# A change to a kernel

A Trainium2 kernel in raw Bass. Each change is traced through the code before it is run; then its result is given, and at the end why.

## The inputs

From the reference program:

~~~python
kernel_name = 'mk_seq_preln_d1_jaxref_r4_9e9750'
~~~

The reference program's inputs, by name, type and shape:

~~~text
L0_attn_X: float32 [2, 2048, 256]
L0_attn_Wq: float32 [256, 256]
L0_attn_Wv: float32 [256, 256]
L0_attn_q_norm_w: float32 [16, 16]
L0_attn_v_norm_w: float32 [16, 16]
L0_ffn_Wg: float32 [256, 32]
L0_ffn_W1: float32 [32, 256, 128]
L0_ffn_W2: float32 [32, 128, 256]
L0_ffn_W3: float32 [32, 256, 128]
L0_ffn_Ws1: float32 [256, 256]
L0_ffn_Ws2: float32 [256, 256]
L0_ffn_Ws3: float32 [256, 256]
~~~

## The kernel

This version passes the check below. Parts that the changes do not touch are left out, as marked.

~~~python
from contextlib import ExitStack
import concourse.bass as bass
from concourse import mybir
F32 = mybir.dt.float32
BF16 = mybir.dt.bfloat16
I32 = mybir.dt.int32
U32 = mybir.dt.uint32
ALU = mybir.AluOpType
ACT = mybir.ActivationFunctionType
AX_X = mybir.AxisListType.X
P = 128
LN_EPS = 1e-5
RMS_EPS = 1e-8
TOP_K = 4
CAP_FACTOR = 4
class Tile:
    def __init__(self, t, ring, turn=None):
        self.t, self.ring = t, ring
        self.b = ring % 2
        self.turn = turn
def pipelined(eng, n, unroll, lead, depth, step, before_loop=None):
    def peeled(i):
        def tile_of(skew):
            return Tile(i - skew, (i - skew) % 4, i // unroll) if 0 <= i - skew < n else None
        step(tile_of)
    for i in range(n + depth):
        if i == lead and before_loop is not None:
            before_loop()
        peeled(i)
def wait(eng, sem, count, most=None):
    if isinstance(count, int):
        if count <= 0:
            return
        if most is not None:
            count = min(count, most)
    eng.wait_ge(sem, count)
def wait_at_ends(eng, sem, count, most=None):
    if isinstance(count, int):
        wait(eng, sem, count, most)
def build(nc, X, Wq, Wv, q_norm_w, v_norm_w, Wg, W1, W2, W3, Ws1, Ws2, Ws3, out):
    B, L, D = X.shape
    H, d = q_norm_w.shape
    E = Wg.shape[1]
    F = W1.shape[2]
    FS = Ws1.shape[1]
    T = B * L
    NT = T // P
    NTB = L // P
    KC = D // P
    FC = FS // P
    PAIRS = T * TOP_K
    CAP = CAP_FACTOR * PAIRS // E
    NBE = T // P
    NB = E * NBE
    NJ = PAIRS // P + E
    HG = P // d
    NP_ = H // 2
    TG = 512
    NG = T // TG
    assert D == 256 and d == 16 and F == 128 and FS == 256 and E == 32
    ctx = ExitStack()
    with ctx:
        def sb(name, shape, dt=F32):
            return ctx.enter_context(nc.sbuf_tensor(name, shape, dt))
        def pb(name):
            return ctx.enter_context(nc.psum_tensor(name, [P, 512], F32))
        def sem(name):
            return ctx.enter_context(nc.semaphore(name))
        xn2_rows = nc.dram_tensor("xn2_rows", [T, D], F32).ap()
        lists = nc.dram_tensor("lists", [(NB + 1) * P, 1], F32).ap()
        y_rows = nc.dram_tensor("y_rows", [NJ * P, D], F32).ap()
# ... lines 72 to 79 left out
        ws2 = sb("ws2", [P, FC, D])
        ident = sb("ident", [P, P])
        tri = sb("tri", [P, P])
        keep = sb("keep", [P, NT + 2])
# ... lines 84 to 140 left out
        def part(width):
            cut[0] += width
            assert cut[0] <= E * D
            return arena[:, cut[0] - width:cut[0]]
# ... lines 145 to 150 left out
        xn = part(512).rearrange("p (b c) -> p b c", b=2)
        xnT = part(512).rearrange("p (b g m) -> p b g m", b=2, g=2)
        oT = part(512).rearrange("p (b g l) -> p b g l", b=2, g=2)
        xn2 = part(512).rearrange("p (b c) -> p b c", b=2)
        x2T = part(512).rearrange("p (b g l) -> p b g l", b=2, g=2)
        wqv = part(KC * 512).rearrange("p (k c) -> p k c", k=KC)
        wq_in = s_sb.rearrange("p j g r l -> p (j g r l)")[:, 0:512].rearrange("p (k c) -> p k c", k=2)
        wv_in = s_sb.rearrange("p j g r l -> p (j g r l)")[:, 512:1024].rearrange("p (k c) -> p k c", k=2)
# ... lines 159 to 197 left out
        inside = sb("inside", [P, NT * TOP_K])
        pT0, pT1, pQV, pO = pb("pT0"), pb("pT1"), pb("pQV"), pb("pO")
        pS = [pb(f"pS{j}") for j in range(4)]
        names = """var1_done var2_done ln_done guess_done msq_done gg_done mgg_done fac_done x_first x_rest w_in wc_in wg_in consts_pool consts_dve wt_ps wt_done
            stats1 mean1 rstd1 xn_done xnT_ps xnT_done qv_ps sq_done ss_done rms_done qn_done v_done
            qT_ps qm_done qT_done scores_ps masked state_ps raw_done state_done o_ps oT_done
            ot_ps x2_done stats2 mean2 rstd2 xn2_done x2T_ps x2T_done logits_ps
            lg_done max_done nmx_done exp_done rin_done prob_done top_done ix_done ixf_done oh_done mask_done
            mcum_done rank_ps place_done placed_done pos_done pos_kept pid_done lists_padded
# ... lines 207 to 209 left out
        S = {n: sem(n) for n in names}
# ... lines 211 to 218 left out
        POOL_CONSTS = 27
        def settled(eng, sem, count):
            wait(eng, sem, count)
            if not isinstance(count, int):
                eng.sem_inc(passed[eng.engine], 1)
        block = ctx.enter_context(nc.Block())
        @block.sync
        def _(sp):
# ... lines 227 to 244 left out
            def step(tile_of):
                if (a := tile_of(3)) is not None:
                    wait(sp, S["xn2_done"], a.t + 1)
                    sp.dma_start(xn2_rows.rearrange("(t p) c -> t p c", p=P)[bass.ds(a.t, 1)].rearrange("a p c -> (a p) c"),
                                 xn2[:, a.b, :]).then_inc(stored[a.b], 16)
            pipelined(sp, NT, 2, lead_a, 5, step)
            sp.wait_ge(S["o_ps"], NT)
            sp.wait_ge(S["ot_ps"], NT)
            sp.wait_ge(S["logits_ps"], NT)
            for b in range(2):
                sp.wait_ge(stored[b], 16 * NT // 2)
            sp.dma_start(w2[:], W2.rearrange("e p c -> p e c")).then_inc(S["w2_in"], 16)
            def store_step(tile_of):
                if (a := tile_of(7)) is not None:
                    wait(sp, S["y_done"], a.t + 1)
                    sp.dma_start(y_rows.rearrange("(t p) c -> t p c", p=P)[bass.ds(a.t, 1)].rearrange("a p c -> (a p) c"),
                                 y[:, a.ring, :]).then_inc(put[a.ring], 16)
            pipelined(sp, NJ, 4, lead_b, 8, store_step)
            def out_step(tile_of):
                if (a := tile_of(0)) is not None:
                    wait(sp, S["summed"], a.t + 1)
                    sp.dma_start(out_tiles[bass.ds(a.t, 1)].rearrange("a p c -> (a p) c"),
                                 xall[:, bass.ds(a.t, 1), :].rearrange("p a c -> p (a c)")).then_inc(final[a.b], 16)
# ... lines 268 to 271 left out
        def _(pool):
            def pool_wait(sem, count):
                settled(pool, sem, count)
            pool.memset(pad, float(PAIRS)).then_inc(S["consts_pool"], 1)
            c = [1]
            def chain(ins):
                c[0] += 1
                ins.then_inc(S["consts_pool"], 1)
                pool.wait_ge(S["consts_pool"], c[0])
            chain(pool.memset(ident[:], 0.0))
            chain(pool.affine_select(out=ident[:], in_=ident[:], compare_op=ALU.not_equal, fill=1.0, base=0,
                                     pattern=[[-1, P]], channel_multiplier=1))
            chain(pool.memset(tri[:], 1.0))
# ... lines 285 to 313 left out
            def scatter(a, k):
                pool.indirect_dma_start(out=lists, out_offset=bass.IndirectOffsetOnAxis(ap=posi[:, a.b, k:k + 1], axis=0),
                                        in_=pid[:, a.b, k:k + 1], in_offset=None).then_inc(scattered[a.b], 16)
            def step(tile_of):
                if (a := tile_of(0)) is not None:
                    pool_wait(S["mean1"], a.t + 1)
                    pool_wait(S["xn_done"], a.t - 1)
                    pool.tensor_scalar(var1[:], mv1[:, a.b, 1:2], LN_EPS, None, ALU.add).then_inc(S["var1_done"], 1)
                    pool_wait(S["var1_done"], a.t + 1)
                    pool.tensor_tensor(rs1[:, a.b:a.b + 1], var1[:], minus_half[:], ALU.pow
                                       ).then_inc(S["rstd1"], 1)
                if (a := tile_of(6)) is not None:
                    pool_wait(scattered[a.b], (a.t - a.b) * 32)
                    pool.tensor_copy(pid[:, a.b, :], pair_all[:, bass.ds(a.t, 1), :].rearrange("p a k -> p (a k)")
                                     ).then_inc(S["pid_done"], 1)
                    pool_wait(S["pid_done"], a.t + 1)
                    pool_wait(S["pos_done"], a.t + 1)
                    scatter(a, 0)
                    scatter(a, 1)
                if (a := tile_of(4)) is not None:
                    pool_wait(S["mean2"], a.t + 1)
                    pool_wait(S["xn2_done"], a.t - 1)
                    pool.tensor_scalar(var2[:], mv2[:, a.b, 1:2], LN_EPS, None, ALU.add).then_inc(S["var2_done"], 1)
                    pool_wait(S["var2_done"], a.t + 1)
                    pool.tensor_tensor(rs2[:, a.b:a.b + 1], var2[:], minus_half[:], ALU.pow
                                       ).then_inc(S["rstd2"], 1)
                if (a := tile_of(1)) is not None:
                    pool_wait(S["guess_done"], a.t + 1)
                    pool_wait(S["v_done"], a.t - 1)
                    pool.tensor_scalar(msq[:], ss[:, a.b, :], RMS_EPS, None, ALU.add).then_inc(S["msq_done"], 1)
                    pool.tensor_tensor(gg[:], guess[:], guess[:], ALU.mult).then_inc(S["gg_done"], 1)
                    pool_wait(S["msq_done"], a.t + 1)
                    pool_wait(S["gg_done"], a.t + 1)
                    pool.tensor_tensor(mgg[:], msq[:], gg[:], ALU.mult).then_inc(S["mgg_done"], 1)
                    pool_wait(S["mgg_done"], a.t + 1)
                    pool.tensor_scalar(fac[:], mgg[:], -0.5, 1.5, ALU.mult, ALU.add).then_inc(S["fac_done"], 1)
                    pool_wait(S["fac_done"], a.t + 1)
                    pool.tensor_tensor(rr[:, a.b, :], guess[:], fac[:], ALU.mult).then_inc(S["rms_done"], 1)
                if (a := tile_of(6)) is not None:
                    scatter(a, 2)
                    scatter(a, 3)
                if (a := tile_of(2)) is not None:
                    for j in range(2):
                        pool_wait(S["s_copied"], 2 * a.t + j + 1)
                        v = s_sb[:, j].rearrange("p g r l -> p (g r) l")
                        pool.affine_select(out=v, in_=v, compare_op=ALU.is_ge, fill=0.0, base=0,
                                           pattern=[[0, 4], [1, P]], channel_multiplier=-1).then_inc(S["masked_pool"], 1)
# ... lines 361 to 369 left out
            def expert_step(tile_of):
                if (a := tile_of(1)) is not None:
                    pool_wait(S["xT_ps"], a.t - 3)
                    pool_wait(S["bcopy"], a.t + 1)
                    pool.indirect_dma_start(out=xg[:, a.ring, :], out_offset=None, in_=xn2_rows,
                                            in_offset=bass.IndirectOffsetOnAxis(ap=tok_b[:, a.ring:a.ring + 1], axis=0)
                                            ).then_inc(gathered[a.ring], 16)
# ... lines 377 to 380 left out
            def rows_step(tile_of):
                if (a := tile_of(0)) is not None:
                    pool_wait(S["summed"], a.t - 3)
                    pool_wait(S["rcopy"], a.t + 1)
                    for k in range(TOP_K):
                        pool.indirect_dma_start(out=rows[:, a.ring, k, :], out_offset=None, in_=y_rows,
                                                in_offset=bass.IndirectOffsetOnAxis(ap=row_b[:, a.ring, k:k + 1], axis=0)
                                                ).then_inc(rows_in[a.ring], 16)
            pipelined(pool, NT, 4, 4, 0, rows_step)
        @block.scalar
        def _(act):
            for k in range(KC):
                act.wait_ge(S["wt_ps"], k + 1)
                act.copy(wqv[:, k, :], (pT0, pT1)[k][:]).then_inc(S["wt_done"], 1)
            def copy_scores(a, j):
                wait(act, S["scores_ps"], 4 * a.t + j + 1)
                wait(act, S["o_ps"], a.t)
                act.copy(s_sb[:, j].rearrange("p g r l -> p (g r l)"), pS[j][:]).then_inc(S["s_copied"], 1)
            def step(tile_of):
                if (a := tile_of(5)) is not None:
                    wait(act, S["nmx_done"], a.t + 1)
                    wait(act, S["prob_done"], a.t - 1)
                    act.activation(ex[:, a.b, :], lg[:, a.b, :], ACT.Exp, bias=nmx[:, a.b:a.b + 1], scale=1.0,
                                   accum_out=se[:, a.b:a.b + 1]).then_inc(S["exp_done"], 1)
                if (a := tile_of(1)) is not None:
                    wait(act, S["qv_ps"], a.t + 1)
                    wait(act, S["ss_done"], a.t)
                    act.activation(sq, pQV[:], ACT.Square, scale=float(d) ** -0.5).then_inc(S["sq_done"], 1)
                if (a := tile_of(2)) is not None:
                    wait(act, S["qT_ps"], a.t + 1)
                    wait(act, S["scores_ps"], 4 * a.t)
                    for r in range(2):
                        for g in range(KC):
                            last = act.activation(qm[:, r, g, :], pT1[:, g * P:(g + 1) * P], ACT.Copy,
                                                  scale=mwq[:, r, g:g + 1])
                    last.then_inc(S["qm_done"], 1)
                if (a := tile_of(1)) is not None:
                    wait(act, S["ss_done"], a.t + 1)
                    act.activation(lnm[:], ss[:, a.b, :], ACT.Ln, bias=eps_col[:]).then_inc(S["ln_done"], 1)
                    wait(act, S["ln_done"], a.t + 1)
                    wait(act, S["rms_done"], a.t)
                    act.activation(guess[:], lnm[:], ACT.Exp, scale=-0.5).then_inc(S["guess_done"], 1)
                if (a := tile_of(3)) is not None:
                    wait(act, S["o_ps"], a.t + 1)
                    wait(act, S["ot_ps"], a.t - 1)
                    for g in range(KC):
                        last = act.activation(oT[:, a.b, g, :], pO[:, g * P:(g + 1) * P], ACT.Copy, scale=wvc[:, g:g + 1])
                    last.then_inc(S["oT_done"], 1)
                if (a := tile_of(2)) is not None:
                    wait(act, S["o_ps"], a.t)
                    act.copy(qT, pT1[:, 0:D].rearrange("p (g m) -> p g m", g=KC)).then_inc(S["qT_done"], 1)
                if (a := tile_of(4)) is not None:
                    wait(act, S["x2T_ps"], a.t + 1)
                    wait(act, S["logits_ps"], a.t - 1)
                    src = pT0[:, 0:D].rearrange("p (g m) -> p g m", g=KC)
                    act.copy(x2T[:, a.b], src)
                    act.copy(x2T_all[:].rearrange("p k (t l) -> p k t l", l=P)[:, :, bass.ds(a.t, 1), :].rearrange("p k a l -> p k (a l)"),
                             src).then_inc(S["x2T_done"], 1)
                if (a := tile_of(2)) is not None:
                    copy_scores(a, 0)
                if (a := tile_of(0)) is not None:
                    wait(act, S["xnT_ps"], a.t + 1)
                    wait(act, S["qv_ps"], a.t - 1)
                    wait(act, S["scores_ps"], 4 * (a.t - 1))
                    act.copy(xnT[:, a.b], pT0[:, 0:D].rearrange("p (g m) -> p g m", g=KC)).then_inc(S["xnT_done"], 1)
                if (a := tile_of(2)) is not None:
                    copy_scores(a, 1)
                if (a := tile_of(5)) is not None:
                    wait(act, S["rank_ps"], a.t + 1)
                    wait(act, S["placed_done"], a.t)
                    act.copy(rk[:], pT1[:, 0:E]).then_inc(S["rk_done"], 1)
                if (a := tile_of(4)) is not None:
                    wait(act, S["logits_ps"], a.t + 1)
                    wait(act, S["nmx_done"], a.t - 1)
                    wait(act, S["exp_done"], a.t - 1)
                    act.copy(lg[:, a.b, :], pO[:, 0:E]).then_inc(S["lg_done"], 1)
            act.wait_ge(S["wc_in"], 64)
            act.wait_ge(S["consts_pool"], POOL_CONSTS)
            act.wait_ge(S["consts_dve"], 8)
            act.preload_act_table_set("natural_log_exp_and_others")
            pipelined(act, NT, 2, lead_a, 6, step)
            act.preload_act_table(ACT.Silu)
            def expert_step(tile_of):
                if (a := tile_of(4)) is not None:
                    wait(act, S["xT_ps"], a.t + 1)
                    wait(act, S["hb_ps"], a.t - 1)
                    act.copy(xgT[:, a.b], pT0[:, 0:D].rearrange("p (g m) -> p g m", g=KC)).then_inc(S["xT_done"], 1)
                if (a := tile_of(5)) is not None:
                    wait(act, S["hb_ps"], a.t + 1)
                    wait(act, S["ge_done"], a.t - 1)
                    act.activation(sge[:, a.b, :], pS[a.b][:, 0:F], ACT.Silu).then_inc(S["sge_done"], 1)
                if (a := tile_of(7)) is not None:
                    wait(act, S["y_ps"], a.t + 1)
                    wait(act, put[a.ring], (a.t - a.ring) * 4)
                    act.copy(y[:, a.ring, :], pS[2 + a.b][:, 0:D]).then_inc(S["y_done"], 1)
            pipelined(act, NJ, 4, lead_b, 8, expert_step)
            for b in range(4):
                act.wait_ge(put[b], 16 * NJ // 4)
            def shared_step(tile_of):
                if (a := tile_of(0)) is not None:
                    for m in range(FC):
                        wait(act, S["h_ps"], FC * a.t + m + 1)
                        wait(act, S["gsh_done"], FC * (a.t - 1) + m + 1)
                        act.activation(sg[:, m, :], pS[2 * m][:], ACT.Silu).then_inc(S["silu_done"], 1)
            pipelined(act, NG, 2, 2, 1, shared_step)
        @block.tensor
        def _(pe):
            pe.wait_ge(S["w_in"], 32)
            pe.wait_ge(S["consts_pool"], POOL_CONSTS)
            for k in range(KC):
                for n, w in enumerate((wq_in, wv_in)):
                    for o in range(KC):
                        at = n * D + o * P
                        last = pe.transpose((pT0, pT1)[k][:, at:at + P], w[:, o, k * P:(k + 1) * P], ident[:])
                last.then_inc(S["wt_ps"], 1)
            pe.wait_ge(S["wt_done"], KC)
            pe.wait_ge(S["consts_dve"], 5)
            pe.wait_ge(S["wg_in"], 16)
            def step(tile_of):
                if (a := tile_of(1)) is not None:
                    wait(pe, S["xnT_done"], a.t + 1)
                    wait(pe, S["v_done"], a.t)
                    for k in range(KC):
                        last = pe.matmul(pQV[:], xnT[:, a.b, k, :], wqv[:, k, :], start=(k == 0), stop=(k == KC - 1))
                    last.then_inc(S["qv_ps"], 1)
                if (a := tile_of(4)) is not None:
                    wait(pe, S["oT_done"], a.t + 1)
                    wait(pe, S["masked"], 2 * a.t + 4, 2 * NT)
                    wait_at_ends(pe, S["x2_done"], a.t)
                    for g in range(KC):
                        last = pe.transpose(pS[3][:, g * P:(g + 1) * P], oT[:, a.b, g, :], ident[:])
                    last.then_inc(S["ot_ps"], 1)
                if (a := tile_of(2)) is not None:
                    wait(pe, S["qn_done"], a.t + 1)
                    wait(pe, S["rk_done"], a.t - 3)
                    wait(pe, S["qT_done"], a.t)
                    for g in range(KC):
                        last = pe.transpose(pT1[:, g * P:(g + 1) * P], qn[:, a.b, g * P:(g + 1) * P], ident[:])
                    last.then_inc(S["qT_ps"], 1)
                if (a := tile_of(3)) is not None:
                    wait(pe, S["qT_done"], a.t + 1)
                    wait(pe, S["state_done"], a.t)
                    wait(pe, S["lg_done"], a.t - 1)
                    wait_at_ends(pe, S["oT_done"], a.t)
                    wait(pe, S["masked"], 2 * a.t + 2)
                    wait(pe, S["masked_pool"], 2 * a.t + 2)
                    for g in range(KC):
                        pe.matmul(pO[:, g * P:(g + 1) * P], w_bd[:, a.b, g * P:(g + 1) * P], qT[:, g, :],
                                  start=(g == 0), stop=False, skip_group_check=True)
                    for g in range(KC):
                        for r in range(2):
                            for j in range(4):
                                last = pe.matmul(pO[32 * j:32 * j + 32, g * P:(g + 1) * P],
                                                 vp[:, a.b, 4 * g + j, r:r + 2, :], s_sb[:, j, g, r, :],
                                                 start=False, stop=(r == 1), skip_group_check=True)
                    last.then_inc(S["o_ps"], 1)
                if (a := tile_of(2)) is not None:
                    wait(pe, S["v_done"], a.t + 1)
                    wait_at_ends(pe, S["raw_done"], a.t)
                    wait_at_ends(pe, S["x2T_done"], a.t - 2)
                    for g in range(KC):
                        last = pe.matmul(pT0[:, g * P:(g + 1) * P], xn[:, a.b, g * P:(g + 1) * P],
                                         vp[:, a.b, 4 * g:4 * g + 4, 0:3:2, :], start=True, stop=True)
                    last.then_inc(S["state_ps"], 1)
                    wait(pe, S["qm_done"], a.t + 1)
                    wait(pe, S["x2_done"], a.t - 1)
                    wait_at_ends(pe, S["masked"], 2 * a.t)
                    wait_at_ends(pe, S["s_copied"], 2 * a.t)
                for g, j in ((g, j) for g in range(KC) for j in range(4)):
                    if (a := tile_of(2)) is not None:
                        last = pe.matmul(pS[j][:, g * 256:(g + 1) * 256], xnT[32 * j:32 * j + 32, a.b, g, :],
                                         qm[32 * j:32 * j + 32, :, g, :], start=(g == 0), stop=True,
                                         skip_group_check=True)
                        if g == KC - 1:
                            last.then_inc(S["scores_ps"], 1)
                    if (g, j) == (KC - 1, 1) and (a := tile_of(4)) is not None:
                        wait(pe, S["xn2_done"], a.t + 1)
                        wait(pe, S["raw_done"], a.t + 3, NT)
                        wait_at_ends(pe, S["x2T_done"], a.t)
                        for c in range(KC):
                            last = pe.transpose(pT0[:, c * P:(c + 1) * P], xn2[:, a.b, c * P:(c + 1) * P], ident[:])
                        last.then_inc(S["x2T_ps"], 1)
                if (a := tile_of(5)) is not None:
                    wait(pe, S["mask_done"], a.t + 1)
                    wait(pe, S["mcum_done"], a.t)
                    wait(pe, S["qT_done"], a.t + 4, NT)
                    wait_at_ends(pe, S["rk_done"], a.t)
                    pe.matmul(pT1[:, 0:E], tri_bf[:], mask[:, a.b, :], start=True, stop=False)
                    pe.matmul(pT1[:, 0:E], ones_bf[:], mcum[:, a.b, :], start=False, stop=True).then_inc(S["rank_ps"], 1)
                if (a := tile_of(0)) is not None:
                    wait(pe, S["xn_done"], a.t + 1)
                    wait(pe, S["x2T_done"], a.t - 3)
                    wait_at_ends(pe, S["raw_done"], a.t - 1)
                    for g in range(KC):
                        last = pe.transpose(pT0[:, g * P:(g + 1) * P], xn[:, a.b, g * P:(g + 1) * P], ident[:])
                    last.then_inc(S["xnT_ps"], 1)
                if (a := tile_of(4)) is not None:
                    wait(pe, S["x2T_done"], a.t + 1)
                    wait(pe, S["oT_done"], a.t + 2, NT)
                    wait_at_ends(pe, S["lg_done"], a.t)
                    for k in range(KC):
                        last = pe.matmul(pO[:, 0:E], x2T[:, a.b, k, :], wg[:, k, :], start=(k == 0), stop=(k == KC - 1))
                    last.then_inc(S["logits_ps"], 1)
            pipelined(pe, NT, 2, lead_a, 6, step)
            pe.wait_ge(S["mcum_done"], NT)
            pe.wait_ge(S["rk_done"], NT)
            pe.matmul(pT1[:, 0:E], ones_bf[:], mcum[:, NT % 2, :], start=True, stop=True).then_inc(S["cnt_ps"], 1)
            pe.wait_ge(S["tab_blk"], 1)
            for n in range(2):
                last = pe.matmul(pT1[0:1, n * P:(n + 1) * P], ejc[:, n:n + 1], ident[:], start=True, stop=True)
            last.then_inc(S["erow_ps"], 1)
            pe.wait_ge(S["tab_lj_in"], 32)
            pe.transpose(pT0[:, 0:P], lj[:, 0, :], ident[:])
            pe.transpose(pT0[:, P:NJ], lj[0:NJ - P, 1, :], ident[0:NJ - P, 0:NJ - P]).then_inc(S["tab_ps"], 1)
            pe.wait_ge(S["tab_done"], 1)
            pe.wait_ge(S["erow_done"], 1)
            pe.wait_ge(S["w13_in"], 16 * 2 * KC)
            pe.wait_ge(S["w2_in"], 16)
            pe.wait_ge(S["masked"], 2 * NT)
            number = [pe.alloc_register(f"expert{n}") for n in range(4)]
            def load_number(a):
                pe.reg_load(number[a.ring], erow[0:1, bass.ds(a.t, 1)])
            def expert_of(a):
                return nc.s_assert_within(pe.snap(number[a.ring]), 0, E - 1, skip_runtime_bounds_check_because="the table holds experts 0 .. E-1 only")
            def expert_step(tile_of):
                if (a := tile_of(4)) is not None:
                    wait(pe, gathered[a.ring], (a.t - a.ring) * 4 + 16)
                    wait(pe, S["xT_done"], a.t)
                    for g in range(KC):
                        last = pe.transpose(pT0[:, g * P:(g + 1) * P], xg[:, a.ring, g * P:(g + 1) * P], ident[:])
                    last.then_inc(S["xT_ps"], 1)
                if (a := tile_of(5)) is not None:
                    e = expert_of(a)
                    wait(pe, S["xT_done"], a.t + 1)
                    wait(pe, S["ge_done"], a.t - 1)
                    for k in range(KC):
                        last = pe.matmul(pS[a.b][:, 0:2 * F], xgT[:, a.b, k, :],
                                         w13[:, bass.ds(e, 1), k, :, :].rearrange("p a n f -> p (a n f)"),
                                         start=(k == 0), stop=(k == KC - 1))
                    last.then_inc(S["hb_ps"], 1)
                if (a := tile_of(4)) is not None:
                    load_number(a)
                if (a := tile_of(6)) is not None:
                    wait(pe, S["ge_done"], a.t + 1)
                    wait(pe, S["gT_done"], a.t)
                    pe.transpose(pT1[:, 0:P], ge[:, a.b, :], ident[:]).then_inc(S["gT_ps"], 1)
                if (a := tile_of(7)) is not None:
                    e = expert_of(a)
                    wait(pe, S["gT_done"], a.t + 1)
                    wait(pe, S["y_done"], a.t - 1)
                    pe.matmul(pS[2 + a.b][:, 0:D], geT[:, a.b, :],
                              w2[:, bass.ds(e, 1), :].rearrange("p a c -> p (a c)"), start=True, stop=True
                              ).then_inc(S["y_ps"], 1)
            pipelined(pe, NJ, 4, lead_b, 8, expert_step)
            pe.wait_ge(S["y_done"], NJ)
            pe.wait_ge(S["ws_in"], 48)
            def shared_step(tile_of):
                if (a := tile_of(0)) is not None:
                    for m in range(FC):
                        wait(pe, S["gsh_done"], FC * (a.t - 1) + m + 1)
                        for n in range(2):
                            for k in range(KC):
                                last = pe.matmul(pS[2 * m + n][:], ws13[:, k, n, m * P:(m + 1) * P],
                                                 x2T_all[:, k, bass.ds(a.t * TG, TG)], start=(k == 0), stop=(k == KC - 1))
                        last.then_inc(S["h_ps"], 1)
                if (a := tile_of(1)) is not None:
                    wait(pe, S["gsh_done"], FC * (a.t + 1))
                    for q in range(TG // P):
                        wait(pe, S["z_done"], 4 * a.t + q - 1)
                        for m in range(FC):
                            last = pe.matmul((pQV, pO)[q % 2][:, 0:D], gsh[:, a.b, m, q * P:(q + 1) * P], ws2[:, m, :],
                                             start=(m == 0), stop=(m == FC - 1))
                        last.then_inc(S["z_ps"], 1)
            pipelined(pe, NG, 2, 4, 1, shared_step)
        @block.vector
        def _(dve):
            dve.wait_ge(S["consts_pool"], POOL_CONSTS)
            dve.wait_ge(S["wc_in"], 64)
            c = [0]
            def chain(ins):
                c[0] += 1
                ins.then_inc(S["consts_dve"], 1)
                dve.wait_ge(S["consts_dve"], c[0])
            chain(dve.tensor_scalar(par_i[:], par_i[:], 4, 1, ALU.logical_shift_right, ALU.bitwise_and))
            chain(dve.tensor_copy(par_f[:, 1:2], par_i[:]))
            chain(dve.tensor_scalar(par_f[:, 0:1], par_f[:, 1:2], -1.0, 1.0, ALU.mult, ALU.add))
            chain(dve.tensor_copy(eidx[:], eidx_i[:]))
            chain(dve.tensor_copy(pair_all[:].rearrange("p t k -> p (t k)"), pair_i[:]))
            chain(dve.tensor_scalar(ebase[:], eidx[:, 0:E], float(T), None, ALU.mult))
            for r in range(2):
                chain(dve.tensor_scalar(mwq[:, r, :], wqc[:], par_f[:, r:r + 1], None, ALU.mult))
            for g in range(KC):
                chain(dve.tensor_scalar(head_mask[:, g, :], head_mask[:, g, :], wqc[:, g:g + 1], None, ALU.mult))
            chain(dve.tensor_copy(jc[:], jc_i[:]))
            def x_tile(a):
                return xall[:, bass.ds(a.t, 1), :].rearrange("p a c -> p (a c)")
            def step(tile_of):
                a0, a1, a2, a4, a5, a6 = (tile_of(s) for s in (0, 1, 2, 4, 5, 6))
                if a0 is not None:
                    dve.bn_stats(st[:], x_tile(a0)).then_inc(S["stats1"], 1)
                if a6 is not None:
                    wait(dve, S["rk_done"], a6.t + 1)
                    dve.tensor_tensor(place[:], rk[:], ebase[:], ALU.add).then_inc(S["placed_done"], 1)
                if a5 is not None:
                    settled(dve, S["lg_done"], a5.t + 1)
                    dve.max(m8[:], lg[:, a5.b, :]).then_inc(S["max_done"], 1)
                if a0 is not None:
                    settled(dve, S["stats1"], a0.t + 1)
                    dve.bn_aggr(mv1[:, a0.b, :], st[:]).then_inc(S["mean1"], 1)
                if a6 is not None:
                    wait(dve, S["placed_done"], a6.t + 1)
                    dve.tensor_tensor(ohr[:], oh[:], place[:].unsqueeze(1).to_broadcast([P, TOP_K, E]), ALU.mult
                                      ).then_inc(S["place_done"], 1)
                if a5 is not None:
                    wait(dve, S["max_done"], a5.t + 1)
                    wait(dve, S["exp_done"], a5.t - 1)
                    dve.tensor_scalar(nmx[:, a5.b:a5.b + 1], m8[:, 0:1], -1.0, None, ALU.mult).then_inc(S["nmx_done"], 1)
                if a6 is not None:
                    wait(dve, S["place_done"], a6.t + 1)
                    dve.tensor_reduce(pos[:], ohr[:], AX_X, ALU.add).then_inc(S["pos_kept"], 1)
                if a6 is not None:
                    wait(dve, S["pos_kept"], a6.t + 1)
                    wait(dve, scattered[a6.b], (a6.t - a6.b) * 32)
                    dve.tensor_copy(posi[:, a6.b, :], pos[:]).then_inc(S["pos_done"], 1)
                    dve.tensor_copy(posi_all[:, bass.ds(a6.t, 1), :].rearrange("p a k -> p (a k)"), pos[:])
                if a5 is not None:
                    t1 = a5.t + 1
                    wait(dve, S["exp_done"], t1)
                    dve.reciprocal(rin[:], se[:, a5.b:a5.b + 1]).then_inc(S["rin_done"], 1)
                if a4 is not None:
                    wait(dve, S["ot_ps"], a4.t + 1)
                    dve.tensor_tensor(x_tile(a4), x_tile(a4), pS[3][:, 0:D], ALU.add).then_inc(S["x2_done"], 1)
                if a5 is not None:
                    wait(dve, S["rin_done"], t1)
                    dve.tensor_scalar(prob[:], ex[:, a5.b, :], rin[:], None, ALU.mult).then_inc(S["prob_done"], 1)
                if a4 is not None:
                    settled(dve, S["x2_done"], a4.t + 1)
                    dve.bn_stats(st2[:], x_tile(a4)).then_inc(S["stats2"], 1)
                if a1 is not None:
                    wait(dve, S["sq_done"], a1.t + 1)
                    wait(dve, S["rms_done"], a1.t - 1)
                    dve.tensor_reduce(ss[:, a1.b, :], sq.rearrange("p (h e) -> p h e", e=d), AX_X, ALU.add
                                      ).then_inc(S["ss_done"], 1)
                if a5 is not None:
                    settled(dve, S["prob_done"], t1)
                    dve.max(t8[:], prob[:]).then_inc(S["top_done"], 1)
                if a4 is not None:
                    settled(dve, S["stats2"], a4.t + 1)
                    dve.bn_aggr(mv2[:, a4.b, :], st2[:]).then_inc(S["mean2"], 1)
                if a5 is not None:
                    settled(dve, S["top_done"], t1)
                    dve.max_index(ix[:], t8[:], prob[:]).then_inc(S["ix_done"], 1)
                    dve.tensor_copy(wts[:, bass.ds(a5.t, 1), :].rearrange("p a k -> p (a k)"), t8[:, 0:TOP_K])
                if a5 is not None:
                    wait(dve, S["ix_done"], t1)
                    dve.tensor_copy(ixf[:], ix[:, 0:TOP_K]).then_inc(S["ixf_done"], 1)
                if a2 is not None:
                    wait(dve, S["state_ps"], a2.t + 1)
                    dve.scalar_tensor_tensor(out=w_raw[:], in0=w_raw[:], scalar=keep[:, bass.ds(a2.t, 1)], in1=pT0[:, 0:D],
                                             op0=ALU.mult, op1=ALU.add).then_inc(S["raw_done"], 1)
                if a5 is not None:
                    wait(dve, S["ixf_done"], t1)
                    dve.tensor_tensor(oh[:], eidx[:, 0:E].unsqueeze(1).to_broadcast([P, TOP_K, E]),
                                      ixf[:].unsqueeze(2).to_broadcast([P, TOP_K, E]), ALU.is_equal).then_inc(S["oh_done"], 1)
                if a2 is not None:
                    wait(dve, S["raw_done"], a2.t + 1)
                    wait(dve, S["o_ps"], a2.t)
                    dve.scalar_tensor_tensor(out=w_bd[:, 1 - a2.b, :], in0=w_raw[:], scalar=keep[:, bass.ds(a2.t + 1, 1)],
                                             in1=head_mask[:].rearrange("p g c -> p (g c)"), op0=ALU.mult, op1=ALU.mult
                                             ).then_inc(S["state_done"], 1)
                if a5 is not None:
                    wait(dve, S["oh_done"], t1)
                    with nc.allow_low_precision("0 and 1 are exact"):
                        dve.tensor_reduce(mask[:, a5.b, :], oh[:].rearrange("p k e -> p e k"), AX_X, ALU.add
                                          ).then_inc(S["mask_done"], 1)
                if a0 is not None:
                    wait(dve, S["rstd1"], a0.t + 1)
                    wait(dve, S["state_ps"], a0.t - 1)
                    dve.tensor_scalar(xn[:, a0.b, :], x_tile(a0), mv1[:, a0.b, 0:1], rs1[:, a0.b:a0.b + 1],
                                      ALU.subtract, ALU.mult).then_inc(S["xn_done"], 1)
                if a4 is not None:
                    wait(dve, S["rstd2"], a4.t + 1)
                    wait(dve, S["x2T_ps"], a4.t - 1)
                    wait(dve, stored[a4.b], (a4.t - a4.b) * 8)
                    dve.tensor_scalar(xn2[:, a4.b, :], x_tile(a4), mv2[:, a4.b, 0:1], rs2[:, a4.b:a4.b + 1],
                                      ALU.subtract, ALU.mult).then_inc(S["xn2_done"], 1)
                if a5 is not None:
                    wait(dve, S["mask_done"], t1)
                    wait(dve, S["rank_ps"], a5.t)
                    dve.tensor_tensor(mcum[:, 1 - a5.b, :], mcum[:, a5.b, :], mask[:, a5.b, :], ALU.add
                                      ).then_inc(S["mcum_done"], 1)
                if a1 is not None:
                    wait(dve, S["rms_done"], a1.t + 1)
                    wait(dve, S["qT_ps"], a1.t - 1)
                    dve.tensor_tensor(qn[:, a1.b, :].rearrange("p (h e) -> p h e", e=d), pQV[:, 0:D].rearrange("p (h e) -> p h e", e=d),
                                      rr[:, a1.b, 0:H].unsqueeze(2).to_broadcast([P, H, d]), ALU.mult).then_inc(S["qn_done"], 1)
                    wait(dve, S["o_ps"], a1.t - 1)
                    dve.tensor_tensor(vp[:, a1.b, :, 0:3:2, :], pQV[:, D:2 * D].rearrange("p (n r e) -> p n r e", r=2, e=d),
                                      rr[:, a1.b, H:2 * H].rearrange("p (n r) -> p n r", r=2).unsqueeze(3).to_broadcast([P, NP_, 2, d]),
                                      ALU.mult).then_inc(S["v_done"], 1)
                if a2 is not None:
                    for j in (2, 3):
                        wait(dve, S["scores_ps"], 4 * a2.t + j + 1)
                        wait(dve, S["o_ps"], a2.t)
                        dve.tensor_tensor(s_sb[:, j].rearrange("p g r l -> p (g r) l"), pS[j][:].rearrange("p (n l) -> p n l", l=P),
                                          tri[:].unsqueeze(1).to_broadcast([P, 4, P]), ALU.mult).then_inc(S["masked"], 1)
            dve.wait_ge(S["x_first"], 16)
            pipelined(dve, NT, 2, lead_a, 6, step, lambda: dve.wait_ge(S["x_rest"], 16))
            r = [0]
            def tab(ins):
                r[0] += 1
                ins.then_inc(S["tabs"], 1)
                dve.wait_ge(S["tabs"], r[0])
            dve.wait_ge(S["cnt_ps"], 1)
            tab(dve.tensor_scalar(cnt_i[:], pT1[:, 0:E], float(P - 1), None, ALU.add))
            tab(dve.tensor_scalar(nt_i[:], cnt_i[:], 7, None, ALU.logical_shift_right))
            tab(dve.tensor_copy(ntf[:], nt_i[:]))
            tab(dve.tensor_tensor_scan(endt[:], ones_f[:], ntf[:], 0.0, ALU.mult, ALU.add))
            for n in range(2):
                tab(dve.tensor_scalar(behind[:, n, :], endt[:], jc[:, n:n + 1], None, ALU.is_le))
            tab(dve.tensor_reduce(ej[:], behind[:], AX_X, ALU.add))
            tab(dve.tensor_tensor(bnt[:], behind[:], ntf[:].unsqueeze(1).to_broadcast([P, 2, E]), ALU.mult))
            tab(dve.tensor_reduce(stj[:], bnt[:], AX_X, ALU.add))
            tab(dve.tensor_tensor(jrel[:], jc[:], stj[:], ALU.subtract))
            tab(dve.scalar_tensor_tensor(out=blk[:], in0=ej[:], scalar=float(NBE), in1=jrel[:], op0=ALU.mult, op1=ALU.add))
            tab(dve.tensor_scalar(blk_i[:], blk[:], float(NB), None, ALU.min))
            tab(dve.tensor_scalar(ejc[:], ej[:], float(E - 1), None, ALU.min))
            dve.tensor_copy(jrel[:], jc[:]).then_inc(S["tab_blk"], 1)
            flat_w = wts[:].rearrange("p t k -> p (t k)")
            tab(dve.tensor_scalar(rank_i[:], posi_all[:].rearrange("p t k -> p (t k)"), T - 1, None, ALU.bitwise_and))
            tab(dve.tensor_scalar(inside[:], rank_i[:], float(CAP), None, ALU.is_lt))
            tab(dve.tensor_tensor(flat_w, flat_w, inside[:], ALU.mult))
            tab(dve.memset(shift[:], 0.0))
            tab(dve.tensor_tensor(shift[:, 0:E], endt[:], ntf[:], ALU.subtract))
            tab(dve.scalar_tensor_tensor(out=shift[:, 0:E], in0=shift[:, 0:E], scalar=float(P), in1=ebase[:], op0=ALU.mult,
                                         op1=ALU.subtract))
            flat_pos = posi_all[:].rearrange("p t k -> p (t k)")
            tab(dve.tensor_scalar(place_e[:], flat_pos, T.bit_length() - 1, None, ALU.logical_shift_right))
            tab(dve.tensor_copy(place_ef[:], place_e[:]))
            tab(dve.tensor_copy(rowf[:], flat_pos))
            dve.wait_ge(S["erow_ps"], 1)
            dve.tensor_copy(erow[:], pT1[0:1, 0:256]).then_inc(S["erow_done"], 1)
            dve.wait_ge(S["tab_ps"], 1)
            tab(dve.tensor_copy(slot_i[:], pT0[:, 0:NJ]))
            tab(dve.tensor_scalar(tok_i[:], slot_i[:], 2, None, ALU.logical_shift_right))
            tab(dve.tensor_scalar(tok_i[:], tok_i[:], float(T - 1), None, ALU.min))
            dve.engine_nop().then_inc(S["tab_done"], 1)
            def expert_step(tile_of):
# ... lines 829 to 832 left out
                if (a := tile_of(0)) is not None and a.ring == 2:
                    wait(dve, S["moved_done"], a.turn + 1)
                    dve.tensor_tensor(rowf[:], rowf[:], moved[:], ALU.add).then_inc(S["row_tab"], 1)
                if (a := tile_of(0)) is not None:
                    wait(dve, gathered[a.ring], (a.t - a.ring) * 4)
                    dve.tensor_copy(tok_b[:, a.ring:a.ring + 1], tok_i[:, bass.ds(a.t, 1)]).then_inc(S["bcopy"], 1)
                if (a := tile_of(6)) is not None:
                    wait(dve, S["gT_ps"], a.t + 1)
                    wait(dve, S["y_ps"], a.t - 1)
                    dve.tensor_copy(geT[:, a.b, :], pT1[:, 0:P]).then_inc(S["gT_done"], 1)
                if (a := tile_of(5)) is not None:
                    wait(dve, S["sge_done"], a.t + 1)
                    wait(dve, S["gT_ps"], a.t - 1)
                    dve.tensor_tensor(ge[:, a.b, :], sge[:, a.b, :], pS[a.b][:, F:2 * F], ALU.mult).then_inc(S["ge_done"], 1)
            pipelined(dve, NJ, 4, lead_b, 8, expert_step)
            tab(dve.tensor_copy(row_i[:].rearrange("p t k -> p (t k)"), rowf[:]))
            QT_ = TG // P
            for t in range(QT_):
                dve.tensor_copy(row_b[:, t, :], row_i[:, t, :]).then_inc(S["rcopy"], 1)
            def group_step(tile_of):
                if (a := tile_of(0)) is not None:
                    for m in range(FC):
                        wait(dve, S["silu_done"], FC * a.t + m + 1)
                        wait(dve, S["z_ps"], QT_ * (a.t - 1))
                        dve.tensor_tensor(gsh[:, a.b, m, :], sg[:, m, :], pS[2 * m + 1][:], ALU.mult).then_inc(S["gsh_done"], 1)
                if (a := tile_of(1)) is not None:
                    for q in range(QT_):
                        t = a.t * QT_ + q
                        xt = xall[:, bass.ds(t, 1), :].rearrange("p a c -> p (a c)")
                        wait(dve, S["z_ps"], t + 1)
                        dve.tensor_tensor(xt, xt, (pQV, pO)[q % 2][:, 0:D], ALU.add).then_inc(S["z_done"], 1)
                        wait(dve, S["z_done"], t + 1)
                        wait(dve, rows_in[q], 16 * TOP_K * (a.t + 1))
                        for k in range(TOP_K):
                            ins = dve.scalar_tensor_tensor(out=xt, in0=rows[:, q, k, :],
                                                           scalar=wts[:, bass.ds(t, 1), k:k + 1].rearrange("p a k -> p (a k)"),
                                                           in1=xt, op0=ALU.mult, op1=ALU.add)
                            if k < TOP_K - 1:
                                ins.then_inc(S["added"], 1)
# ... lines 872 to 878 left out
_INS = ["L0_attn_X", "L0_attn_Wq", "L0_attn_Wv", "L0_attn_q_norm_w", "L0_attn_v_norm_w", "L0_ffn_Wg", "L0_ffn_W1",
        "L0_ffn_W2", "L0_ffn_W3", "L0_ffn_Ws1", "L0_ffn_Ws2", "L0_ffn_Ws3"]
def kernel(**inputs):
# ... lines 882 to 884 left out
    from concourse.bass_utils import run_bass_kernel_spmd as _run
    nc = _bacc.Bacc("TRN2", target_bir_lowering=False, num_devices=1)
    arrays, args = {}, []
    for name in _INS:
        a = _np.ascontiguousarray(inputs[name])
        arrays[f"in_{name}"] = a
        args.append(nc.dram_tensor(f"in_{name}", a.shape, _mybir.dt.from_np(a.dtype), kind="ExternalInput").ap())
    shape = inputs["L0_attn_X"].shape
    args.append(nc.dram_tensor("out", shape, _mybir.dt.float32, kind="ExternalOutput").ap())
# ... lines 894 to 897 left out
~~~

## The check

Each version is built for the chip and then run in the instruction-level simulator with its race detector on. The run must end, and the outputs must be finite and agree with the reference within bounds. A version can fail by a data race, a semaphore race, a deadlock, NaN or inf, wrong values, a read of memory that it has not written, or a refusal by the build. The simulator fills memory that was never written with NaN and refuses most reads of bytes that still belong to an earlier tile.

## Change 1, to the kernel above

~~~diff
--- before.py
+++ after.py
@@ -497,19 +497,18 @@
             pe.wait_ge(S["consts_dve"], 5)
             pe.wait_ge(S["wg_in"], 16)
             def step(tile_of):
+                if (a := tile_of(4)) is not None:
+                    wait(pe, S["oT_done"], a.t + 1)
+                    wait(pe, S["x2_done"], a.t)
+                    for g in range(KC):
+                        last = pe.transpose(pT1[:, D + g * P:D + (g + 1) * P], oT[:, a.b, g, :], ident[:])
+                    last.then_inc(S["ot_ps"], 1)
                 if (a := tile_of(1)) is not None:
                     wait(pe, S["xnT_done"], a.t + 1)
                     wait(pe, S["v_done"], a.t)
                     for k in range(KC):
                         last = pe.matmul(pQV[:], xnT[:, a.b, k, :], wqv[:, k, :], start=(k == 0), stop=(k == KC - 1))
                     last.then_inc(S["qv_ps"], 1)
-                if (a := tile_of(4)) is not None:
-                    wait(pe, S["oT_done"], a.t + 1)
-                    wait(pe, S["masked"], 2 * a.t + 4, 2 * NT)
-                    wait_at_ends(pe, S["x2_done"], a.t)
-                    for g in range(KC):
-                        last = pe.transpose(pS[3][:, g * P:(g + 1) * P], oT[:, a.b, g, :], ident[:])
-                    last.then_inc(S["ot_ps"], 1)
                 if (a := tile_of(2)) is not None:
                     wait(pe, S["qn_done"], a.t + 1)
                     wait(pe, S["rk_done"], a.t - 3)
@@ -709,7 +708,7 @@
                     dve.reciprocal(rin[:], se[:, a5.b:a5.b + 1]).then_inc(S["rin_done"], 1)
                 if a4 is not None:
                     wait(dve, S["ot_ps"], a4.t + 1)
-                    dve.tensor_tensor(x_tile(a4), x_tile(a4), pS[3][:, 0:D], ALU.add).then_inc(S["x2_done"], 1)
+                    dve.tensor_tensor(x_tile(a4), x_tile(a4), pT1[:, D:2 * D], ALU.add).then_inc(S["x2_done"], 1)
                 if a5 is not None:
                     wait(dve, S["rin_done"], t1)
                     dve.tensor_scalar(prob[:], ex[:, a5.b, :], rin[:], None, ALU.mult).then_inc(S["prob_done"], 1)
~~~

### Trace

1. The diff, hunk by hunk.
 - PE hunk: the `ot` transposes of tile t move ahead of the `qv` matmuls and write `pT1[:, 256:512]` instead of `pS[3][:, 0:256]`. The wait on `masked` goes; `x2_done` becomes a plain `wait`.
 - DVE hunk: the x2 add reads `pT1[:, 256:512]` instead of `pS[3][:, 0:D]`.

2. Operands. `pb` gives `[P, 512]` F32, which is 2 KiB per partition, so `pT1` is one bank. With D = 256, g = 0 writes columns 256:384 and g = 1 writes 384:512, within bounds. The DVE add has one PSUM input and one SBUF input, which is legal. The shape is unchanged.

3. Removed waits. `masked` 2t+4 protected `pS[3]` from the DVE reading scores there; the transpose no longer touches that bank. Scores in `pS[3]` still wait on `wait_at_ends(pe, S["masked"], 2 * a.t)`, and int counts make this a real wait. That loss is harmless. The wait on `x2_done` is the same number as before, since `wait_at_ends` also waits for ints.

4. Does the new order deadlock? At trip i, `ot(i-4)` needs `oT_done` i-3, produced by ACT in trip i-1 after `o_ps(i-4)` of PE trip i-1. It also needs `x2_done` i-4, produced by DVE in trip i-1. Both lie one trip back, and nothing there needs PE's trip i. No cycle.

5. Who else uses bank `pT1`? PE writes 0:256 for `qT_ps` and 0:32 for `rank_ps`. ACT reads 0:256 twice (`qm`, then `qT`) and 0:32 (`rk`). The columns are disjoint from 256:512, but all 128 partitions of the same bank are involved. The Trainium skill's PSUM page says that two engines in one bank and quadrant at once collide even at disjoint columns, so order must be kept by bank, not by address.

6. Is the `ot` write ordered after ACT's reads of `pT1`? Take i = 4, `ot(0)`. It waits for `oT_done` >= 1 and `x2_done` 0 (returns at once). In ACT's trip 3 the order is: `sq(2)`, `qm(1)` reading `pT1`, guess, `oT(0)`, then `act.copy(qT, pT1[:, 0:D]...)` for tile 1. So `oT_done` = 1 is reached before that copy. PE's earlier waits in trip 3: `o_ps(0)` waited for `qT_done` 1, which is tile 0; the scores waited for `qm_done` 2; the rank block has no tile yet. PE's wait for `qT_done` 2 comes only at `qT(2)`, after `ot(0)`. So PE may write `pT1` columns 256:512 while ACT reads 0:256. Unordered.

7. Middle trip, i = 10, `ot(6)`. In trip 9 rank(4) waited for `qT_done` 8, so the qT copy of tile 7 is past. But rank(4) is then read by `act.copy(rk[:], pT1[:, 0:E])`, late in ACT's trip 9, after `oT(6)`. `ot(6)` waits for `oT_done` 7 and `x2_done` 6. Logits(5), between them on PE, waits for `x2T_done` 6 and `oT_done` 7, both issued before the rk copy. The wait `rk_done` >= a.t - 3 = 5 belongs to `qT(8)`, later. Unordered again.

8. Is the DVE read ordered against PE's next writes? After `ot(6)`, PE runs `qT(8)` into `pT1[:, 0:256]`, waiting for `qn_done` 9, `rk_done` 5, `qT_done` 8. DVE made `qn(8)` in trip 9, while the x2 add of tile 6 is in DVE trip 10. No wait there covers `x2_done` 7; that comes only at the scores, `wait(pe, S["x2_done"], a.t - 1)`. So the DVE read of 256:512 and the PE write of 0:256 can overlap. The same holds at i = 4 with x2(0) and qT(2).

9. Remaining places. Rank(5) in trip 10 waits for `mask_done` 6, which DVE issues after x2(6) and its settled wait: ordered. Does rank's `start=True` harm ot's data? It clears bits, not data, and nothing accumulates in 256:512. The tail `cnt` matmul waits for `mcum_done` NT and `rk_done` NT, both after the last add. The bytes themselves are never overwritten early, so values would stay right if no collision occurred.

10. Weighing. Three pairs on bank `pT1` are unordered: ot against ACT's qT copy at the ramp, ot against ACT's rk copy in steady trips, and the x2 read against qT transposes. The earliest is at trip 4. None leads to a hang, and no unwritten memory is read. The forecast is that the race detector stops the run on a PSUM bank conflict in `pT1`.

Verdict before the run: it fails with a data race (chance of passing: 6 in 100).

### Result

The version failed with a data race.

~~~text
PsumBankConflict: PSUM bank conflict (core 0): PE WRITE(pT1) and the earlier Activation READ(pT1) both use PSUM bank 1, partitions 0-31, and nothing orders them: the earlier instruction is Activation instruction #28 and engine PE is only synchronized with Activation instructions through #27.
Prior Instruction I-3204 : ACT TensorCopy wait:S[o_ps]>=1 out=[dt.float32@w2_set+3584:[[8192, 128], [1, 256]]] in=[dt.float32@pT1_set:[[512, 128], [1, 256]]]  update:S[qT_done]++1
Current Instruction I-6120 :  PE Matmult wait:S[oT_done]>=1 out=[dt.float32@pT1_set+256:[[512, 128], [1, 128]]] in=[dt.float32@ident_set:[[128, 128], [1, 128]], dt.float32@w2_set+5632:[[8192, 128], [1, 128]]] start_tensor_calc=True stop_tensor_calc=True is_transpose=True tile_size=(128, 128) tile_position=(0, 0) 
~~~

## Trying a fix

Step 6 names this fault: the PE write at pT1+256 for tile 0 waits only for oT_done>=1, while ACT #28 copies tile 1's qT; PE knows ACT through #27. Steps 7 and 8 name its siblings. The bank needs waits on qT_done, rk_done and x2_done.

~~~diff
--- before.py
+++ after.py
@@ -501,4 +501,6 @@
                     wait(pe, S["oT_done"], a.t + 1)
                     wait(pe, S["x2_done"], a.t)
+                    wait(pe, S["qT_done"], a.t + 2, NT)
+                    wait(pe, S["rk_done"], a.t - 1)
                     for g in range(KC):
                         last = pe.transpose(pT1[:, D + g * P:D + (g + 1) * P], oT[:, a.b, g, :], ident[:])
@@ -513,4 +515,5 @@
                     wait(pe, S["qn_done"], a.t + 1)
                     wait(pe, S["rk_done"], a.t - 3)
+                    wait(pe, S["x2_done"], a.t - 1)
                     wait(pe, S["qT_done"], a.t)
                     for g in range(KC):
~~~

Before ot(i-4), tile i-3's qT copy makes qT_done i-2, and tile i-6's rk copy makes rk_done i-5; both belong to ACT's trip i-1. Before qT(i-2), x2(i-4) makes x2_done i-3, and it needs only the ot now issued first. Rank follows x2 through mask_done, so ACT and DVE reads are separated too. No cycle appears, and the cap NT covers the tail. The remaining risk is an order that the removed masked wait gave a left-out line. Chance of passing: 90 in 100.

The patched version passed the check.

The run confirms that the patched version passes; it was not run on a chip. The patch cures the fault and keeps the early `ot` and its place in `pT1`. It gives up overlap: `ot` now waits for ACT's copies, and `qT` for the x2 add. No run tested the three waits separately. "it needs only the ot now issued first" is false: DVE's trip has earlier waits, among them `lg_done` and `exp_done`.

## Why change 1 failed

The rule goes by PSUM bank and quadrant, so disjoint columns do not help. Before the change `ot` wrote `pS[3]`, another bank, whose DVE readers `wait(pe, S["masked"], 2 * a.t + 4, 2 * NT)` covered.

A run on the chip could go wrong: the Trainium skill's PSUM page says such an overlap raises `PSUM_COLLISION`, and colliding readers mostly get wrong data. Whether the two overlap in time was not run.

The trace in hindsight. Step 6 decided it and names exactly the reported pair. One false count, in step 10: "Three pairs on bank `pT1` are unordered". There are at least four: in trip 10 ACT's `qm(8)` reads `pT1[:, 0:256]` after `qT_ps` 9, while DVE's `x2(6)` reads `pT1[:, 256:512]` after `ot_ps` 7, and no printed wait of the failing version orders them; the Trainium skill's PSUM page counts reads against reads.

The first result settles the ramp pair at trip 4. The `rk` pair of step 7 and the x2 pair of step 8 were not reported by a run of their own; the patched version orders both, and the fourth pair too, since `qT(8)` now waits for `x2_done` 7. No step rested on left-out lines.

To carry over. When a change moves a result into spare columns of a PSUM bank that another engine reads or writes, check that each new write and read is ordered, before or after, against every other engine's access to that bank and quadrant, not just to its own columns; a wait on an increment that the other engine makes before its read does not cover that read.
